# A change to a kernel

A Trainium2 kernel in Tile for eight cores. Each change is traced through the code before it is run; then its result is given, and at the end why.

## The inputs

From the reference program:

~~~python
kernel_name = 'mk_decoder_postln_d1_seqx_r4_336016'
~~~

The reference program's inputs, by name, type and shape, before any split over the cores:

~~~text
x: bfloat16 [16, 256, 512]
ctx_512: bfloat16 [16, 256, 128]
L0_attn_Wq: bfloat16 [3, 512, 512]
L0_attn_Wk: bfloat16 [3, 512, 512]
L0_attn_Wv: bfloat16 [3, 512, 512]
L0_attn_fc_w: bfloat16 [512, 512]
L0_attn_fc_b: bfloat16 [512]
L0_xattn_Wq: bfloat16 [512, 512]
L0_xattn_Wkv_expand: bfloat16 [1024, 128]
L0_xattn_Wout: bfloat16 [512, 512]
L0_ffn_gate_w: bfloat16 [64, 512]
L0_ffn_w_gate: bfloat16 [64, 512, 352]
L0_ffn_w_up: bfloat16 [64, 512, 352]
L0_ffn_w_down: bfloat16 [64, 352, 512]
L0_ffn_sh_gate: bfloat16 [704, 512]
L0_ffn_sh_up: bfloat16 [704, 512]
L0_ffn_sh_down: bfloat16 [512, 704]
~~~

## The kernel

This version passes the check below. Parts that the changes do not touch are left out, as marked.

~~~python
import numpy as np
import concourse.bass as bass
import concourse.tile as tile
from concourse import mybir
from concourse.kernels.custom_comms import mesh
BF = mybir.dt.bfloat16
F16 = mybir.dt.float16
F32 = mybir.dt.float32
U32 = mybir.dt.uint32
ALU = mybir.AluOpType
ACT = mybir.ActivationFunctionType
AX = mybir.AxisListType
RG = [list(range(8))]
CORES = ("core_a", "core_b", "hbm")
H, F, FSH, NE, CAP = 512, 352, 704, 64, 128
def input_shard_spec():
    return {
        "L0_attn_Wq": (None, None, CORES),
        "L0_ffn_w_gate": (CORES, None, None),
        "L0_ffn_w_up": (CORES, None, None),
        "L0_ffn_w_down": (CORES, None, None),
    }
def kernel(tc, ins, outs):
    with tc.sbuf_pool(name="sb", bufs=1) as sb, tc.psum_pool(name="pp", bufs=1) as pp:
        Kern(tc, ins, outs[0], sb, pp).run()
def drain(gen):
    for _ in gen:
        pass
class Kern:
    def __init__(self, tc, ins, out, sb, pp):
        self.tc, self.nc, self.ins, self.out, self.sb, self.pp = tc, tc.nc, ins, out, sb, pp
        nc = tc.nc
        self.V, self.S, self.G, self.T = nc.vector, nc.scalar, nc.gpsimd, nc.tensor
        self.ev = 0
        self.debt = 0.0
        self.ew = {}
        self.filler = iter(())
    def t(self, name, shape, dt, bufs=1, tag=None):
        kw = {} if tag is None else {"tag": tag}
        return self.sb.tile(shape, dt, name=name, bufs=bufs, **kw)
    def k2(self, name, shape, dt):
        return self.t(name, shape, dt, 9, "K2")
    def w4(self, name, shape, dt=BF):
        return self.t(name, shape, dt, 4, "W4")
    def m8(self, name, shape, dt=BF):
        return self.t(name, shape, dt, 4, "M8")
    def big(self, name, shape, dt=BF):
        return self.t(name, shape, dt, 3, "BIG")
    def bank(self):
        return self.pp.tile([128, 512], F32, name="mm", bufs=4)
    def bank2(self):
        return self.pp.tile([128, 2, 512], F32, name="s", bufs=2)
    def main(self, gen):
        for _, slack in gen:
            self.debt += slack
            while self.debt > 0:
                c = next(self.filler, None)
                if c is None:
                    self.debt = 0.0
                    break
                self.debt -= c[0]
    def copy(self, out_, in_):
        self.ev += 1
        if self.ev % 5 in (1, 3):
            self.V.tensor_copy(out=out_, in_=in_)
        else:
            self.S.copy(out=out_, in_=in_)
    def transpose_to(self, dst, blocks):
        dt = blocks[0].dtype
        tp = self.pp.tile([128, 1024], dt, name="tp", bufs=4, tag="mm")
        o = 0
        for s in blocks:
            n, m = s.shape[0], s.shape[1]
            self.T.transpose(tp[0:m, o:o + n], s, (self.ident16 if dt == F16 else self.ident)[0:n, 0:n])
            o += n
        src = tp[0:m, 0:o]
        if len(dst.shape) == 3:
            src = src.rearrange("p (a b) -> p a b", a=dst.shape[1])
        self.copy(dst, src)
    def weight_T(self, dst, nat, nrt=4, nct=4):
        for ct in range(0, nct, 2):
            blocks = [nat[:, rt, c * 128:(c + 1) * 128] for c in (ct, ct + 1) for rt in range(nrt)]
            self.transpose_to(dst[:, ct:ct + 2, :], blocks)
            yield 0.55, 0
    def layernorm(self, src, dst):
        V, G = self.V, self.G
        st = self.t("st", [128, 6], F32, 2)
        V.bn_stats(out=st[:], in_=src)
        mv = self.t("mv", [128, 2], F32, 2)
        V.bn_aggr(out=mv[:], in_=st[:])
        r = self.t("rs", [128, 1], F32, 2)
        G.tensor_scalar(out=r[:], in0=mv[:, 1:2], scalar1=1e-5, scalar2=None, op0=ALU.add)
        G.tensor_tensor(out=r[:], in0=r[:], in1=self.mhalf[:], op=ALU.pow)
        V.tensor_scalar(out=dst, in0=src, scalar1=mv[:, 0:1], scalar2=r[:], op0=ALU.subtract, op1=ALU.mult)
    def run(self):
        nc, tc = self.nc, self.tc
        self.pid = nc.partition_id()
        self.x2all = [nc.dram_tensor(f"x2_all{b}", [2048, H], F16) for b in range(2)]
        self.ytab = [nc.dram_tensor(f"y_tab{b}", [2048 + 128, H], BF) for b in range(2)]
        self.x1, self.x1T, self.x2h, self.x2T, self.wms, self.y = {}, {}, {}, {}, {}, {}
        self.first_loads()
        self.consts()
        drain(self.products())
        drain(self.prep())
        for h in range(3):
            drain(self.scores(0, h))
        self.filler = self.second_half()
        self.zero_table(0)
        ET = mybir.EngineType
        with tc.manual_schedule(engines={ET.PE, ET.Activation, ET.DVE, ET.Pool}):
            self.main(self.attn_out(0))
            self.main(self.xattn(0))
            self.main(self.route(0))
            while not self.ew:
                next(self.filler)
            self.main(self.experts(0))
            drain(self.filler)
            drain(self.final(0, True))
        with tc.If(self.more > 0):
            self.zero_table(1)
            drain(self.route(1))
            drain(self.experts(1))
            drain(self.final(1, True))
    def second_half(self):
        for h in range(3):
            yield from self.scores(1, h)
        yield from self.attn_out(1)
        yield from self.shared_prep()
        self.ew = {e: self.load_expert(e) for e in range(8)}
        yield from self.shared(0)
        yield from self.xattn(1)
        yield from self.shared(1)
        yield from self.final(1, False)
    def zero_table(self, b):
        self.nc.sync.dma_start(out=self.ytab[b][:, :].rearrange("(a p) e -> p a e", p=128), in_=self.zero[:].unsqueeze(1).broadcast_to([128, 17, 512]))
    def consts(self):
        sb, V, G = self.sb, self.V, self.G
        def mk(name, shape, dt, fill):
            x = self.t(name, shape, dt)
            G.memset(x[:], fill)
            return x
        def asel(x, pattern, op, fill, base, cm):
            G.affine_select(out=x[:], in_=x[:], pattern=pattern, compare_op=op, fill=fill, base=base, channel_multiplier=cm)
        self.ident = mk("ident", [128, 128], BF, 1.0)
        asel(self.ident, [[1, 128]], ALU.is_equal, 0.0, 0, -1)
        self.ident16 = self.t("ident16", [128, 128], F16)
        G.tensor_copy(out=self.ident16[:], in_=self.ident[:])
        self.mhalf = mk("mhalf", [128, 1], F32, -0.5)
        self.ones1 = mk("ones1", [1, 128], BF, 1.0)
        self.maskneg = mk("maskneg", [128, 128], F32, 0.0)
        asel(self.maskneg, [[-1, 128]], ALU.is_ge, -1.0e30, 0, 1)
        self.sel = mk("sel", [128, 4, 128], F16, 0.0)
        for i in range(4):
            asel(self.sel, [[1, 4], [0, 128]], ALU.not_equal, 1.0, 32 * i, -1)
        self.triu = mk("triu", [128, 128], BF, 1.0)
        asel(self.triu, [[1, 128]], ALU.is_ge, 0.0, 0, -1)
        self.bsu = mk("bsu", [128, 8, 16], BF, 1.0)
        asel(self.bsu, [[16, 8], [1, 16]], ALU.is_gt, 0.0, 0, -1)
        asel(self.bsu, [[-16, 8], [0, 16]], ALU.is_ge, 0.0, 0, 1)
        self.onesq = mk("onesq", [128, 128], BF, 1.0)
        zero = mk("zero", [128, 512], BF, 0.0)
        def iota(name, n, base, cm, step=1):
            x = self.t(name, [128, n], F32)
            G.iota(x[:], pattern=[[step, n]], base=base, channel_multiplier=cm, allow_small_or_imprecise_dtypes=True)
            return x
        self.iota_c = iota("iota_c", 128, 0, 0)
        self.iota_p = iota("iota_p", 1, 0, 1)
        self.iota_p1 = iota("iota_p1", 1, 1, 1)
        self.dump = iota("dump", 1, 2048, 1)
        memb = mk("memb", [128, 8], F32, 1.0)
        asel(memb, [[-16, 8]], ALU.is_ge, 0.0, 0, 1)
        asel(memb, [[16, 8]], ALU.is_ge, 0.0, 15, -1)
        gb = self.t("gb", [128, 8], F32)
        G.iota(gb[:], pattern=[[-2048, 8]], base=0, channel_multiplier=128, allow_small_or_imprecise_dtypes=True)
        self.gbX = self.t("gbX", [128, 8], BF)
        V.tensor_tensor(out=self.gbX[:], in0=gb[:], in1=memb[:], op=ALU.mult)
        self.par = self.t("par", [128, 2], F32)
        V.tensor_reduce(out=self.par[:], in_=memb[:].rearrange("p (a b) -> p b a", b=2), axis=AX.X, op=ALU.add)
        self.lim = self.t("lim", [128, 2], F32)
        V.tensor_scalar(out=self.lim[:], in0=self.par[:], scalar1=200.0, scalar2=None, op0=ALU.mult)
        self.zero = zero
    def first_loads(self):
        nc, ins, pid = self.nc, self.ins, self.pid
        self.xn = self.t("xn", [128, 2, 2, 512], BF)
        self.Wk = self.big("Wk", [128, 3, 4, 512])
        self.Wqs = self.t("Wqs", [128, 3, 4, 2, 64], BF, tag="hsh")
        for j in range(2):
            for h in range(3):
                (nc.sync if j == 0 else nc.scalar).dma_start(out=self.Wqs[:, h, :, j, :], in_=ins["L0_attn_Wq"][h, :, :].rearrange("(k p) e -> p k e", p=128))
        for h in range(3):
            for j, eng in ((0, nc.sync), (2, nc.scalar)):
                eng.dma_start(out=self.Wk[:, h, j:j + 2, :], in_=ins["L0_attn_Wk"][h, j * 128:(j + 2) * 128, :].rearrange("(k p) e -> p k e", p=128))
            if h == 0:
                for b in range(2):
                    nc.sync.dma_start(out=self.xn[:, b, :, :], in_=ins["x"][bass.ds(pid + 8 * b, 1), :, :].rearrange("o (q p) e -> p (o q) e", p=128))
        self.fcb = self.t("fcb", [1, 512], BF)
        nc.scalar.dma_start(out=self.fcb[:], in_=ins["L0_attn_fc_b"][:].unsqueeze(0))
    def nat(self, src, kt, cols, eng=None):
        w = self.w4("nat", [128, 4, 512])
        ap = w[:].rearrange("p a b -> p (a b)")[:, 0:kt * cols].rearrange("p (a b) -> p a b", a=kt)
        (eng or self.nc.sync).dma_start(out=ap, in_=src.rearrange("(k p) e -> p k e", p=128))
        return ap
    def products(self):
        T, V, S = self.T, self.V, self.S
        self.M = []
        for h in range(3):
            mh = self.k2("mh", [128, 512], BF)
            p = self.bank()
            for k in range(4):
                T.matmul(p[:], self.Wqs[:, h, k, :, :].rearrange("p a e -> p (a e)"), self.Wk[:, h, k, :], start=k == 0, stop=k == 3)
            S.copy(out=mh[:], in_=p[:])
            V.tensor_tensor(out=mh[64:128, :], in0=p[64:128, :], in1=mh[64:128, :], op=ALU.subtract)
            m = self.m8("M", [128, 8, 512])
            mesh.tile_mesh_allgather_device(self.tc, m[:], mh[:], "R p f -> S p R f", replica_groups=RG)
            self.M.append(m)
            yield 1.05, 0
        self.xd = self.m8("xd", [128, 8, 512])
        self.xT = self.t("xT", [128, 4, 512], BF)
        for et in range(0, 4, 2):
            self.transpose_to(self.xT[:, et:et + 2, :], [self.xn[:, b, q, e * 128:(e + 1) * 128] for e in (et, et + 1) for b in range(2) for q in range(2)])
        for r in range(8):
            lo = (r % 2) * 64
            for j in range(2):
                self.copy(self.xd[64 * j:64 * j + 64, r, :], self.xT[lo:lo + 64, r // 2, :])
        self.pT = self.t("pT", [128, 12, 256], F16)
        self.rz = self.t("rz", [128, 12], F32)
    def scores(self, b, h):
        T, V, S, xT = self.T, self.V, self.S, self.xT
        sc = 1.0 / float(np.sqrt(512.0))
        cb = slice(b * 256, (b + 1) * 256)
        yhi, ylo = self.k2("yhi", [128, 4, 256], BF), self.k2("ylo", [128, 4, 256], BF)
        for e2 in range(0, 4, 2):
            p = self.bank()
            for j in range(2):
                c = slice((e2 + j) * 128, (e2 + j + 1) * 128)
                for r in range(8):
                    T.matmul(p[:, j * 256:(j + 1) * 256], self.M[h][:, r, c], self.xd[:, r, cb], start=r == 0, stop=r == 7)
            pv = p[:].rearrange("p (a b) -> p a b", a=2)
            S.copy(out=yhi[:, e2:e2 + 2, :], in_=pv)
            V.tensor_tensor(out=ylo[:, e2:e2 + 2, :], in0=pv, in1=yhi[:, e2:e2 + 2, :], op=ALU.subtract)
            yield 2.1, 0
        p = self.bank()
        for mt in range(2):
            i = 0
            for k in range(4):
                for y in (yhi, ylo):
                    T.matmul(p[:, mt * 256:(mt + 1) * 256], xT[:, k, b * 256 + mt * 128:b * 256 + (mt + 1) * 128], y[:, k, :], start=i == 0, stop=i == 7)
                    i += 1
        idx = (b * 3 + h) * 2
        mx = self.t("mx", [128, 2], F32, 2)
        V.tensor_reduce(out=mx[:], in_=p[:].rearrange("p (m n) -> p m n", m=2), axis=AX.X, op=ALU.max)
        ng = self.t("ng", [128, 2], F32, 2)
        V.tensor_scalar(out=ng[:], in0=mx[:], scalar1=-sc, scalar2=None, op0=ALU.mult)
        z = self.t("zz", [128, 2], F32, 2)
        for mt in range(2):
            S.activation(out=self.pT[:, idx + mt, :], in_=p[:, mt * 256:(mt + 1) * 256], func=ACT.Exp, bias=ng[:, mt:mt + 1], scale=sc, accum_out=z[:, mt:mt + 1])
        z3 = self.t("z3", [128, 2], F32, 2)
        V.tensor_scalar(out=z3[:], in0=z[:], scalar1=3.0, scalar2=None, op0=ALU.mult)
        V.reciprocal(out=self.rz[:, idx:idx + 2], in_=z3[:])
        yield 2.1, 0
    def prep(self):
        nc, ins, pid, T, G = self.nc, self.ins, self.pid, self.T, self.G
        wvn = self.big("wvn", [128, 3, 4, 512])
        for h in range(3):
            nc.scalar.dma_start(out=wvn[:, h, :, :], in_=ins["L0_attn_Wv"][h, :, :].rearrange("(k p) e -> p k e", p=128))
        self.wvT = self.big("wvT", [128, 3, 4, 512])
        for h in range(3):
            yield from self.weight_T(self.wvT[:, h, :, :], wvn[:, h, :, :])
        self.fcT = self.t("fcT", [128, 4, 512], BF)
        yield from self.weight_T(self.fcT, self.nat(ins["L0_attn_fc_w"][:, :], 4, 512))
        wkvT = self.k2("wkvT", [128, 1024], BF)
        n = self.nat(ins["L0_xattn_Wkv_expand"][:, :], 8, 128)
        self.transpose_to(wkvT[:], [n[:, k, :] for k in range(8)])
        cT = self.k2("cT", [128, 512], BF)
        cn = self.k2("cn", [128, 2, 2, 128], BF)
        for b in range(2):
            nc.sync.dma_start(out=cn[:, b, :, :], in_=ins["ctx_512"][bass.ds(pid + 8 * b, 1), :, :].rearrange("o (q p) e -> p (o q) e", p=128))
        self.transpose_to(cT[:], [cn[:, b, q, :] for b in range(2) for q in range(2)])
        self.kT = self.t("kT", [128, 4, 512], F16)
        self.va = self.t("va", [128, 4, 16, 33], F16)
        G.memset(self.va[:], 1.0)
        yield 0.8, 0
        for ot in range(4):
            p = self.bank()
            T.matmul(p[:], wkvT[:, ot * 128:(ot + 1) * 128], cT[:], start=True, stop=True)
            self.copy(self.kT[:, ot, :], p[:])
            p = self.bank()
            T.matmul(p[:], cT[:, ot * 128:(ot + 1) * 128], wkvT[:, 512:1024], start=True, stop=True)
            self.copy(self.va[:, ot, :, 0:32], p[:].rearrange("p (h d) -> p h d", h=16))
            yield 0.5, 0
        self.wqxT = self.t("wqxT", [128, 4, 512], BF)
        yield from self.weight_T(self.wqxT, self.nat(ins["L0_xattn_Wq"][:, :], 4, 512))
        self.woT = self.t("woT", [128, 4, 512], BF)
        yield from self.weight_T(self.woT, self.nat(ins["L0_xattn_Wout"][:, :], 4, 512))
        self.gwT = self.t("gwT", [128, 4, 64], BF)
        gwn = self.k2("gwn", [64, 512], BF)
        nc.sync.dma_start(out=gwn[:], in_=ins["L0_ffn_gate_w"][:, :])
        self.transpose_to(self.gwT[:].rearrange("p a b -> p (a b)"), [gwn[:, ct * 128:(ct + 1) * 128] for ct in range(4)])
        yield 0.3, 0
    def shared_prep(self):
        nc, ins = self.nc, self.ins
        self.sgT = self.t("sgT", [128, 4, 704], BF)
        self.suT = self.t("suT", [128, 4, 704], BF)
        self.sdT = self.t("sdT", [128, 6, 512], BF)
        tail = self.k2("shtail", [64, 2, 512], BF)
        for j, (src, dst) in enumerate(((ins["L0_ffn_sh_gate"], self.sgT), (ins["L0_ffn_sh_up"], self.suT))):
            a = self.nat(src[0:512, :], 4, 512)
            b2 = self.nat(src[512:640, :], 1, 512)
            nc.sync.dma_start(out=tail[:, j, :], in_=src[640:704, :])
            for ct in range(4):
                c = slice(ct * 128, (ct + 1) * 128)
                self.transpose_to(dst[:, ct, :], [a[:, k, c] for k in range(4)] + [b2[:, 0, c], tail[:, j, c]])
                yield 0.45, 0
        sd = ins["L0_ffn_sh_down"]
        a = self.nat(sd[:, 0:512], 4, 512)
        b2 = self.nat(sd[:, 512:704], 4, 192)
        for ft in range(0, 4, 2):
            self.transpose_to(self.sdT[:, ft:ft + 2, :], [a[:, k, f * 128:(f + 1) * 128] for f in (ft, ft + 1) for k in range(4)])
            yield 0.55, 0
        self.transpose_to(self.sdT[:, 4, :], [b2[:, k, 0:128] for k in range(4)])
        self.transpose_to(self.sdT[0:64, 5, :], [b2[:, k, 128:192] for k in range(4)])
        yield 0.55, 0
    def load_expert(self, e):
        nc, ins = self.nc, self.ins
        full = self.m8("ew", [128, 8 * F + 3 * 512])
        w = full[:, 0:8 * F].rearrange("p (a k f) -> p a k f", a=2, k=4)
        wd = full[:, 8 * F:8 * F + 3 * 512].rearrange("p (k f) -> p k f", k=3)
        for j, n in enumerate(("w_gate", "w_up")):
            nc.sync.dma_start(out=w[:, j, :, :], in_=ins["L0_ffn_" + n][e, :, :].rearrange("(k p) f -> p k f", p=128))
        nc.sync.dma_start(out=wd[:, 0:2, :], in_=ins["L0_ffn_w_down"][e, 0:256, :].rearrange("(k p) f -> p k f", p=128))
        nc.sync.dma_start(out=wd[0:96, 2, :], in_=ins["L0_ffn_w_down"][e, 256:352, :])
        return w, wd
    def attn_out(self, b):
        T, V, S, G = self.T, self.V, self.S, self.G
        v2 = self.big("v2", [128, 2, 6, 512])
        vhi, vlo = v2[:, 0, :, :], v2[:, 1, :, :]
        for h in range(3):
            for mt in range(2):
                idx, j = (b * 3 + h) * 2 + mt, h * 2 + mt
                p = self.bank()
                for k in range(4):
                    T.matmul(p[:], self.xT[:, k, b * 256 + mt * 128:b * 256 + (mt + 1) * 128], self.wvT[:, h, k, :], start=k == 0, stop=k == 3)
                S.activation(out=vhi[:, j, :], in_=p[:], func=ACT.Copy, scale=self.rz[:, idx:idx + 1])
                V.scalar_tensor_tensor(out=vlo[:, j, :], in0=p[:], scalar=self.rz[:, idx:idx + 1], in1=vhi[:, j, :], op0=ALU.mult, op1=ALU.subtract)
                yield 1.05, 0
        ahi = self.k2("ahi", [128, 4, 256], BF)
        alo = self.k2("alo", [128, 4, 256], BF)
        for dt in range(0, 4, 2):
            p = self.bank()
            for jj in range(2):
                i = 0
                for j in range(6):
                    for v in (vhi, vlo):
                        T.matmul(p[:, jj * 256:(jj + 1) * 256], v[:, j, (dt + jj) * 128:(dt + jj + 1) * 128], self.pT[:, b * 6 + j, :], start=i == 0, stop=i == 11)
                        i += 1
            pv = p[:].rearrange("p (a b) -> p a b", a=2)
            S.copy(out=ahi[:, dt:dt + 2, :], in_=pv)
            V.tensor_tensor(out=alo[:, dt:dt + 2, :], in0=pv, in1=ahi[:, dt:dt + 2, :], op=ALU.subtract)
            yield 3.1, 0
        x1 = self.x1[b] = self.t("x1", [128, 2, 512], F32, bufs=2)
        x1b = self.k2("x1b", [128, 2, 512], F16)
        x1T = self.x1T[b] = self.k2("x1T", [128, 4, 256], F16)
        for q in range(2):
            p = self.bank()
            T.matmul(p[:], self.ident[:], self.xn[:, b, q, :], start=True, stop=False)
            T.matmul(p[:], self.ones1[:], self.fcb[:], start=False, stop=False)
            i = 0
            for k in range(4):
                for a in (ahi, alo):
                    T.matmul(p[:], a[:, k, q * 128:(q + 1) * 128], self.fcT[:, k, :], start=False, stop=i == 7)
                    i += 1
            self.layernorm(p[:], x1[:, q, :])
            G.tensor_copy(out=x1b[:, q, :], in_=x1[:, q, :])
            yield 2.6, 0.5 + 2.5 * q
        self.transpose_to(x1T[:], [x1b[:, q, et * 128:(et + 1) * 128] for et in range(4) for q in range(2)])
        yield 0.55, 1
    def xattn(self, b):
        T, V, S, G = self.T, self.V, self.S, self.G
        sc2 = 1.0 / float(np.sqrt(32.0))
        kT, va, x1T, x1 = self.kT, self.va, self.x1T[b], self.x1[b]
        kc = b * 256
        qT = self.k2("qT", [128, 4, 256], F16)
        for ot in range(0, 4, 2):
            p = self.bank()
            for o in (ot, ot + 1):
                for k in range(4):
                    T.matmul(p[:, (o - ot) * 256:(o - ot + 1) * 256], self.wqxT[:, k, o * 128:(o + 1) * 128], x1T[:, k, :], start=k == 0, stop=k == 3)
            self.copy(qT[:, ot:ot + 2, :], p[:].rearrange("p (a b) -> p a b", a=2))
            yield 1.05, 0.3
        nmx = self.t("nmx", [128, 2, 4, 32], F16, 2)
        G.memset(nmx[:], 0.0)
        for hg in range(4):
            for ip in range(2):
                s = self.bank2()
                for j in range(2):
                    r = slice(32 * (2 * ip + j), 32 * (2 * ip + j) + 32)
                    T.matmul(s[:, j, 0:128], qT[r, hg, 0:128], kT[r, hg, kc:kc + 128], start=True, stop=True)
                    T.matmul(s[:, j, 128:384], qT[r, hg, 128:256], kT[r, hg, kc:kc + 256], start=True, stop=True)
                for lo in (0, 256):
                    V.tensor_tensor(out=s[:, :, lo:lo + 128], in0=s[:, :, lo:lo + 128], in1=self.maskneg[:].unsqueeze(1).broadcast_to([128, 2, 128]), op=ALU.add)
                mx = self.t("mx2", [128, 2, 2], F32, 2)
                V.tensor_reduce(out=mx[:, 0, :], in_=s[:, :, 0:128], axis=AX.X, op=ALU.max)
                V.tensor_reduce(out=mx[:, 1, :], in_=s[:, :, 128:384], axis=AX.X, op=ALU.max)
                V.tensor_scalar(out=nmx[:, :, 2 * ip:2 * ip + 2, hg], in0=mx[:], scalar1=-1.0, scalar2=None, op0=ALU.mult)
                yield 1.6, 1.4
        nmT = self.t("nmT", [128, 2, 128], F16, 2)
        self.transpose_to(nmT[:].rearrange("p a b -> p (a b)"), [nmx[:, q, :, :].rearrange("p a b -> p (a b)") for q in range(2)])
        nmb = nmT[:].rearrange("p a q -> p (a q)")
        P = self.big("P", [128, 4, 4, 384], F16)
# ... lines 410 to 425 left out
        for hh in range(2):
            for q in range(2):
                ob = self.bank()
                o = ob[:, 0:264].rearrange("p (a d) -> p a d", a=8)
                for j in range(8):
                    hd = hh * 8 + j
                    hg, i = hd // 4, hd % 4
                    if q == 0:
                        T.matmul(o[:, j, :], P[:, hg, i, 0:128], va[:, 2 * b, hd, :], start=True, stop=True)
                    else:
                        T.matmul(o[:, j, :], P[:, hg, i, 128:256], va[:, 2 * b, hd, :], start=True, stop=False)
                        T.matmul(o[:, j, :], P[:, hg, i, 256:384], va[:, 2 * b + 1, hd, :], start=False, stop=True)
                rzx = self.t("rzx", [128, 8, 1], F32, 2)
                V.reciprocal(out=rzx[:], in_=o[:, :, 32:33])
                V.tensor_tensor(out=o_sb[:, q, hh * 256:(hh + 1) * 256].rearrange("p (a d) -> p a d", a=8), in0=o[:, :, 0:32], in1=rzx[:].broadcast_to([128, 8, 32]), op=ALU.mult)
                yield 0.8, 0.5
        oT = self.k2("oT", [128, 4, 256], F16)
        self.transpose_to(oT[:], [o_sb[:, q, et * 128:(et + 1) * 128] for et in range(4) for q in range(2)])
        yield 0.55, 1
        x2h = self.x2h[b] = self.k2("x2h", [128, 2, 512], F16)
        x2l = self.k2("x2l", [128, 2, 512], F16)
        for q in range(2):
            p = self.bank()
            for k in range(4):
                T.matmul(p[:], oT[:, k, q * 128:(q + 1) * 128], self.woT[:, k, :], start=k == 0, stop=k == 3)
            V.tensor_tensor(out=x1[:, q, :], in0=p[:], in1=x1[:, q, :], op=ALU.add)
            self.layernorm(x1[:, q, :], x1[:, q, :])
            S.copy(out=x2h[:, q, :], in_=x1[:, q, :])
            V.tensor_tensor(out=x2l[:, q, :], in0=x1[:, q, :], in1=x2h[:, q, :], op=ALU.subtract)
            yield 1.5, 1 + 2 * q
        x2T = self.x2T[b] = self.t("x2T", [128, 4, 256], F16, bufs=2)
        x2lT = self.k2("x2lT", [128, 4, 256], F16)
        self.transpose_to(x2T[:], [x2h[:, q, et * 128:(et + 1) * 128] for et in range(4) for q in range(2)])
        self.transpose_to(x2lT[:], [x2l[:, q, et * 128:(et + 1) * 128] for et in range(4) for q in range(2)])
        yield 1.1, 0.8
        wms = self.wms[b] = self.t("wms", [128, 2, 64], BF, 2)
        for n in range(2):
            p = self.bank()
            i = 0
            for k in range(4):
                for xx in (x2T, x2lT):
                    T.matmul(p[:, 0:64], xx[:, k, n * 128:(n + 1) * 128], self.gwT[:, k, :], start=i == 0, stop=i == 7)
                    i += 1
            lg = self.t("lg", [128, 64], F32, 2)
            V.tensor_copy(out=lg[:], in_=p[:, 0:64])
            m8 = self.t("m8", [128, 8], F32, 2)
            V.max(out=m8[:], in_=lg[:])
            nm = self.t("nm", [128, 1], F32, 2)
# ... lines 474 to 485 left out
    def route(self, b):
        T, V, S, G, tc = self.T, self.V, self.S, self.G, self.tc
# ... lines 488 to 492 left out
        V.tensor_copy(out=wo[:].rearrange("p e g -> p g e"), in_=wma[:].rearrange("p r (q e) -> p (r q) e", q=2)[:, :, bass.ds(self.nc.vector.partition_id() * 8, 8)])
        wflat = wo[:].rearrange("p e g -> p (e g)")
        msk = self.t("msk", [128, 128], BF)
        V.tensor_scalar(out=msk[:], in0=wflat, scalar1=0.0, scalar2=None, op0=ALU.is_ge)
        wr = self.t("wr", [128, 128], BF)
        V.tensor_scalar(out=wr[:], in0=wflat, scalar1=0.0, scalar2=None, op0=ALU.max)
# ... lines 499 to 503 left out
        V.tensor_copy(out=tot[:], in_=p[:, 127:128])
        T.matmul(p[:, 384:385], self.bsu[:].rearrange("p a b -> p (a b)"), tot[:], start=True, stop=True)
        cnt = self.t("cnt", [128, 8], F32, 2)
        V.tensor_reduce(out=cnt[:], in_=p[:, 256:384].rearrange("p (e g) -> p e g", e=8), axis=AX.X, op=ALU.add)
        oex = self.t("oex", [128, 1], F32)
        V.tensor_copy(out=oex[:], in_=p[:, 384:385])
        oin = self.t("oin", [128, 1], F32)
        V.tensor_tensor(out=oin[:], in0=oex[:], in1=tot[:], op=ALU.add)
# ... lines 512 to 517 left out
        A = self.t("A", [128, 128], F32)
        V.tensor_scalar(out=A[:], in0=self.iota_c[:], scalar1=oex[:], scalar2=None, op0=ALU.is_ge)
        oh = self.t("oh", [128, 128], BF)
        V.scalar_tensor_tensor(out=oh[:], in0=self.iota_c[:], scalar=oin[:], in1=A[:], op0=ALU.is_lt, op1=ALU.mult)
# ... lines 522 to 524 left out
        V.tensor_copy(out=base[:], in_=pb[:, 0:8])
# ... lines 526 to 543 left out
        V.tensor_tensor(out=idf[:], in0=tl[:], in1=base[:], op=ALU.add)
        vld = self.t("vld", [128, 8], F32)
        V.tensor_scalar(out=vld[:], in0=cnt[:], scalar1=self.iota_p[:], scalar2=None, op0=ALU.is_gt)
# ... lines 547 to 553 left out
        V.tensor_scalar(out=dm[:], in0=idf[:], scalar1=self.dump[:], scalar2=None, op0=ALU.subtract)
        V.tensor_tensor(out=dm[:], in0=dm[:], in1=vld[:], op=ALU.mult)
        V.tensor_scalar(out=dm[:], in0=dm[:], scalar1=self.dump[:], scalar2=None, op0=ALU.add)
        ids_s = self.t("ids_s", [128, 8], U32, 2)
        ids_g = self.t("ids_g", [128, 8], U32, 2)
        V.tensor_copy(out=ids_s[:], in_=dm[:])
        V.tensor_scalar(out=idf[:], in0=idf[:], scalar1=2047.0, scalar2=None, op0=ALU.min)
        V.tensor_copy(out=ids_g[:], in_=idf[:])
# ... lines 562 to 565 left out
    def remaining(self, wma):
        T, V, nc = self.T, self.V, self.nc
        am = self.k2("am", [128, 1024], BF)
        V.tensor_scalar(out=am[:], in0=wma[:].rearrange("p r f -> p (r f)"), scalar1=0.0, scalar2=None, op0=ALU.is_ge)
        c2 = self.t("c2", [128, 2, 64], F32)
        for j in range(2):
            p = self.bank()
            T.matmul(p[:], self.onesq[:], am[:, j * 512:(j + 1) * 512], start=True, stop=True)
            V.tensor_reduce(out=c2[:, j, :], in_=p[:].rearrange("p (t e) -> p e t", e=64), axis=AX.X, op=ALU.add)
        call = self.t("call", [128, 64], F32)
        V.tensor_tensor(out=call[:], in0=c2[:, 0, :], in1=c2[:, 1, :], op=ALU.add)
        mn = self.t("mn", [128, 1], F32)
        V.tensor_reduce(out=mn[:], in_=call[:], axis=AX.X, op=ALU.min)
        fl = self.t("fl", [128, 1], U32)
        V.tensor_scalar(out=fl[:], in0=mn[:], scalar1=float(CAP), scalar2=None, op0=ALU.is_lt)
        self.more = nc.values_load(fl[0:1, 0:1], min_val=0, max_val=1)
    def shared(self, b):
        T, V, S = self.T, self.V, self.S
        x2T, x2f = self.x2T[b], self.x1[b]
        hsh = self.t("hsh", [128, 6, 256], BF)
        for ft in range(6):
            m = 128 if ft < 5 else 64
            p = self.bank()
            for j, w in enumerate((self.sgT, self.suT)):
                for k in range(4):
                    T.matmul(p[0:m, j * 256:(j + 1) * 256], w[:, k, ft * 128:ft * 128 + m], x2T[:, k, :], start=k == 0, stop=k == 3)
            self.silu_mul(hsh[0:m, ft, :], p[0:m, 0:256], p[0:m, 256:512], [m, 256])
            yield 1.05, 0
        for q in range(2):
            p = self.bank()
            for ft in range(6):
                m = 128 if ft < 5 else 64
                T.matmul(p[:], hsh[0:m, ft, q * 128:(q + 1) * 128], self.sdT[0:m, ft, :], start=ft == 0, stop=ft == 5)
            V.tensor_tensor(out=x2f[:, q, :], in0=p[:], in1=x2f[:, q, :], op=ALU.add)
            yield 1.6, 0
    def silu_mul(self, out_, g, u, shape):
        V, S = self.V, self.S
        n = int(np.prod(shape[1:]))
        th = self.t("th", [128, 384], F16, 2)[0:shape[0], 0:n]
        t2 = self.t("t2", [128, 384], F32, 2)[0:shape[0], 0:n]
        if len(shape) == 3:
            th = th.rearrange("p (a b) -> p a b", a=shape[1])
            t2 = t2.rearrange("p (a b) -> p a b", a=shape[1])
        S.activation(out=th, in_=g, func=ACT.Tanh, scale=0.5)
        V.scalar_tensor_tensor(out=t2, in0=th, scalar=1.0, in1=g, op0=ALU.add, op1=ALU.mult)
        V.scalar_tensor_tensor(out=out_, in0=t2, scalar=0.5, in1=u, op0=ALU.mult, op1=ALU.mult)
    def experts(self, b):
        T, V, S, G, tc = self.T, self.V, self.S, self.G, self.tc
        ids_g, ids_s, wsel = self.lists
        xgs = {}
        def gather(e):
            xgs[e] = self.t("xg", [128, 512], F16, 4)
            G.indirect_dma_start(out=xgs[e][:], out_offset=None, in_=self.x2all[b][:, :], in_offset=bass.IndirectOffsetOnAxis(ap=ids_g[:, e:e + 1], axis=0))
        for e in range(4):
            gather(e)
# ... lines 621 to 656 left out
        T, V, tc = self.T, self.V, self.tc
# ... lines 658 to 672 left out
~~~

## The check

Each version is built for the chip and then run in the instruction-level simulator with its race detector on. The run must end, and the outputs must be finite and agree with the reference within bounds. A version can fail by a data race, a semaphore race, a deadlock, NaN or inf, wrong values, a read of memory that it has not written, or a refusal by the build. The simulator fills memory that was never written with NaN and refuses most reads of bytes that still belong to an earlier tile. Tile gives a tile its slot at its first write; tiles of one tag take their slots in the order in which the code first writes them, while other ready work may be reordered; a deadlock over slots is found when the kernel is built.

## Change 1, to the kernel above

~~~diff
--- before.py
+++ after.py
@@ -16,6 +16,14 @@
 def input_shard_spec():
     return {
         "L0_attn_Wq": (None, None, CORES),
+        "L0_attn_Wv": (None, CORES, None),
+        "L0_attn_fc_w": (CORES, None),
+        "L0_xattn_Wq": (CORES, None),
+        "L0_xattn_Wkv_expand": (CORES, None),
+        "L0_xattn_Wout": (CORES, None),
+        "L0_ffn_sh_gate": (CORES, None),
+        "L0_ffn_sh_up": (CORES, None),
+        "L0_ffn_sh_down": (CORES, None),
         "L0_ffn_w_gate": (CORES, None, None),
         "L0_ffn_w_up": (CORES, None, None),
         "L0_ffn_w_down": (CORES, None, None),
@@ -40,10 +48,8 @@
         return self.sb.tile(shape, dt, name=name, bufs=bufs, **kw)
     def k2(self, name, shape, dt):
         return self.t(name, shape, dt, 9, "K2")
-    def w4(self, name, shape, dt=BF):
-        return self.t(name, shape, dt, 4, "W4")
     def m8(self, name, shape, dt=BF):
-        return self.t(name, shape, dt, 4, "M8")
+        return self.t(name, shape, dt, 5, "M8")
     def big(self, name, shape, dt=BF):
         return self.t(name, shape, dt, 3, "BIG")
     def bank(self):
@@ -70,18 +76,13 @@
         tp = self.pp.tile([128, 1024], dt, name="tp", bufs=4, tag="mm")
         o = 0
         for s in blocks:
-            n, m = s.shape[0], s.shape[1]
+            n, m = s.shape[0], int(np.prod(s.shape[1:]))
             self.T.transpose(tp[0:m, o:o + n], s, (self.ident16 if dt == F16 else self.ident)[0:n, 0:n])
             o += n
         src = tp[0:m, 0:o]
         if len(dst.shape) == 3:
             src = src.rearrange("p (a b) -> p a b", a=dst.shape[1])
         self.copy(dst, src)
-    def weight_T(self, dst, nat, nrt=4, nct=4):
-        for ct in range(0, nct, 2):
-            blocks = [nat[:, rt, c * 128:(c + 1) * 128] for c in (ct, ct + 1) for rt in range(nrt)]
-            self.transpose_to(dst[:, ct:ct + 2, :], blocks)
-            yield 0.55, 0
     def layernorm(self, src, dst):
         V, G = self.V, self.G
         st = self.t("st", [128, 6], F32, 2)
@@ -99,11 +100,17 @@
         self.ytab = [nc.dram_tensor(f"y_tab{b}", [2048 + 128, H], BF) for b in range(2)]
         self.x1, self.x1T, self.x2h, self.x2T, self.wms, self.y = {}, {}, {}, {}, {}, {}
         self.first_loads()
-        self.consts()
+        cs = self.consts()
+        next(cs)
+        self.transposed_x()
         drain(self.products())
-        drain(self.prep())
+        self.weights()
+        drain(cs)
+        self.context()
         for h in range(3):
             drain(self.scores(0, h))
+        drain(self.keys())
+        drain(self.relay())
         self.filler = self.second_half()
         self.zero_table(0)
         ET = mybir.EngineType
@@ -125,7 +132,6 @@
         for h in range(3):
             yield from self.scores(1, h)
         yield from self.attn_out(1)
-        yield from self.shared_prep()
         self.ew = {e: self.load_expert(e) for e in range(8)}
         yield from self.shared(0)
         yield from self.xattn(1)
@@ -143,6 +149,7 @@
             G.affine_select(out=x[:], in_=x[:], pattern=pattern, compare_op=op, fill=fill, base=base, channel_multiplier=cm)
         self.ident = mk("ident", [128, 128], BF, 1.0)
         asel(self.ident, [[1, 128]], ALU.is_equal, 0.0, 0, -1)
+        yield 0, 0
         self.ident16 = self.t("ident16", [128, 128], F16)
         G.tensor_copy(out=self.ident16[:], in_=self.ident[:])
         self.mhalf = mk("mhalf", [128, 1], F32, -0.5)
@@ -193,13 +200,56 @@
             if h == 0:
                 for b in range(2):
                     nc.sync.dma_start(out=self.xn[:, b, :, :], in_=ins["x"][bass.ds(pid + 8 * b, 1), :, :].rearrange("o (q p) e -> p (o q) e", p=128))
+        wn = self.big("wn", [128, 3 * 512 + 5 * 512 + 704 + 128])
+        o = 0
+        self.wn = {}
+        for n, rows, cols, src in (
+            ("v0", 64, 512, ins["L0_attn_Wv"][0, :, :]), ("v1", 64, 512, ins["L0_attn_Wv"][1, :, :]), ("v2", 64, 512, ins["L0_attn_Wv"][2, :, :]),
+            ("fc", 64, 512, ins["L0_attn_fc_w"][:, :]), ("xq", 64, 512, ins["L0_xattn_Wq"][:, :]), ("xo", 64, 512, ins["L0_xattn_Wout"][:, :]),
+            ("kv", 128, 128, ins["L0_xattn_Wkv_expand"][:, :]), ("sg", 88, 512, ins["L0_ffn_sh_gate"][:, :]), ("su", 88, 512, ins["L0_ffn_sh_up"][:, :]),
+            ("sd", 64, 704, ins["L0_ffn_sh_down"][:, :]),
+        ):
+            self.wn[n] = wn[0:rows, o:o + cols]
+            nc.scalar.dma_start(out=self.wn[n], in_=src)
+            o += cols
+        self.cn = self.k2("cn", [128, 2, 2, 128], BF)
+        for b in range(2):
+            nc.sync.dma_start(out=self.cn[:, b, :, :], in_=ins["ctx_512"][bass.ds(pid + 8 * b, 1), :, :].rearrange("o (q p) e -> p (o q) e", p=128))
+        self.gwn = self.k2("gwn", [64, 512], BF)
+        nc.sync.dma_start(out=self.gwn[:], in_=ins["L0_ffn_gate_w"][:, :])
         self.fcb = self.t("fcb", [1, 512], BF)
         nc.scalar.dma_start(out=self.fcb[:], in_=ins["L0_attn_fc_b"][:].unsqueeze(0))
-    def nat(self, src, kt, cols, eng=None):
-        w = self.w4("nat", [128, 4, 512])
-        ap = w[:].rearrange("p a b -> p (a b)")[:, 0:kt * cols].rearrange("p (a b) -> p a b", a=kt)
-        (eng or self.nc.sync).dma_start(out=ap, in_=src.rearrange("(k p) e -> p k e", p=128))
-        return ap
+    def transposed_x(self):
+        self.xd = self.m8("xd", [128, 8, 512])
+        self.xT = self.t("xT", [128, 4, 512], BF)
+        for et in range(0, 4, 2):
+            self.transpose_to(self.xT[:, et:et + 2, :], [self.xn[:, b, q, e * 128:(e + 1) * 128] for e in (et, et + 1) for b in range(2) for q in range(2)])
+        xx = self.m8("xx", [128, 4, 8, 2, 64])
+        for t in range(4):
+            src = self.xn[:, t // 2, t % 2, :].rearrange("p (r e) -> p r e", r=8).unsqueeze(2).broadcast_to([128, 8, 2, 64])
+            (self.V if t % 2 else self.G).tensor_copy(out=xx[:, t, :, :, :], in_=src)
+        for r in range(0, 8, 2):
+            self.transpose_to(self.xd[:, r:r + 2, :], [xx[:, t, r0, :, :].rearrange("p a e -> p (a e)") for r0 in (r, r + 1) for t in range(4)])
+    def weights(self):
+        tc, G, wn = self.tc, self.G, self.wn
+        stg = self.big("stg", [128, 768 + 896 + 1088])
+        g1, g2, g3 = stg[:, 0:768], stg[:, 768:1664], stg[:, 1664:2752]
+        blk = lambda n: [wn[n][:, k * 128:(k + 1) * 128] for k in range(4)]
+        gather = lambda dst, src: mesh.tile_mesh_allgather_device(tc, dst[:], src, "R p f -> S p R f", replica_groups=RG)
+        self.transpose_to(g1, blk("v0") + blk("v1") + blk("v2"))
+        self.wv = self.big("wv", [128, 8, 768])
+        gather(self.wv, g1)
+        self.transpose_to(g2, blk("fc") + blk("xq") + blk("xo") + [wn["kv"]])
+        self.w2 = self.t("w2all", [128, 8, 896], BF)
+        gather(self.w2, g2)
+        G.memset(g3[:, 704 + 320:1088], 0.0)
+        self.transpose_to(g3[:, 0:704], blk("sg") + blk("su"))
+        self.transpose_to(g3[:, 704:704 + 320], [wn["sd"][:, 128 * t:128 * t + 128] for t in range(5)])
+        self.transpose_to(g3[0:64, 704 + 320:1088], [wn["sd"][:, 640:704]])
+        self.w3 = self.big("w3", [128, 8, 704])
+        gather(self.w3, g3[:, 0:704])
+        self.sd = self.t("sd", [128, 8, 384], BF)
+        gather(self.sd, g3[:, 704:1088])
     def products(self):
         T, V, S = self.T, self.V, self.S
         self.M = []
@@ -214,14 +264,6 @@
             mesh.tile_mesh_allgather_device(self.tc, m[:], mh[:], "R p f -> S p R f", replica_groups=RG)
             self.M.append(m)
             yield 1.05, 0
-        self.xd = self.m8("xd", [128, 8, 512])
-        self.xT = self.t("xT", [128, 4, 512], BF)
-        for et in range(0, 4, 2):
-            self.transpose_to(self.xT[:, et:et + 2, :], [self.xn[:, b, q, e * 128:(e + 1) * 128] for e in (et, et + 1) for b in range(2) for q in range(2)])
-        for r in range(8):
-            lo = (r % 2) * 64
-            for j in range(2):
-                self.copy(self.xd[64 * j:64 * j + 64, r, :], self.xT[lo:lo + 64, r // 2, :])
         self.pT = self.t("pT", [128, 12, 256], F16)
         self.rz = self.t("rz", [128, 12], F32)
     def scores(self, b, h):
@@ -258,68 +300,33 @@
         V.tensor_scalar(out=z3[:], in0=z[:], scalar1=3.0, scalar2=None, op0=ALU.mult)
         V.reciprocal(out=self.rz[:, idx:idx + 2], in_=z3[:])
         yield 2.1, 0
-    def prep(self):
-        nc, ins, pid, T, G = self.nc, self.ins, self.pid, self.T, self.G
-        wvn = self.big("wvn", [128, 3, 4, 512])
-        for h in range(3):
-            nc.scalar.dma_start(out=wvn[:, h, :, :], in_=ins["L0_attn_Wv"][h, :, :].rearrange("(k p) e -> p k e", p=128))
-        self.wvT = self.big("wvT", [128, 3, 4, 512])
-        for h in range(3):
-            yield from self.weight_T(self.wvT[:, h, :, :], wvn[:, h, :, :])
-        self.fcT = self.t("fcT", [128, 4, 512], BF)
-        yield from self.weight_T(self.fcT, self.nat(ins["L0_attn_fc_w"][:, :], 4, 512))
-        wkvT = self.k2("wkvT", [128, 1024], BF)
-        n = self.nat(ins["L0_xattn_Wkv_expand"][:, :], 8, 128)
-        self.transpose_to(wkvT[:], [n[:, k, :] for k in range(8)])
+    def context(self):
+        T, G = self.T, self.G
         cT = self.k2("cT", [128, 512], BF)
-        cn = self.k2("cn", [128, 2, 2, 128], BF)
-        for b in range(2):
-            nc.sync.dma_start(out=cn[:, b, :, :], in_=ins["ctx_512"][bass.ds(pid + 8 * b, 1), :, :].rearrange("o (q p) e -> p (o q) e", p=128))
-        self.transpose_to(cT[:], [cn[:, b, q, :] for b in range(2) for q in range(2)])
+        self.transpose_to(cT[:], [self.cn[:, b, q, :] for b in range(2) for q in range(2)])
+        self.gwT = self.t("gwT", [128, 4, 64], BF)
+        self.transpose_to(self.gwT[:].rearrange("p a b -> p (a b)"), [self.gwn[:, ct * 128:(ct + 1) * 128] for ct in range(4)])
         self.kT = self.t("kT", [128, 4, 512], F16)
         self.va = self.t("va", [128, 4, 16, 33], F16)
         G.memset(self.va[:], 1.0)
-        yield 0.8, 0
+        self.cT = cT
+    def keys(self):
+        T, w2, cT = self.T, self.w2, self.cT
+        self.wqT = self.t("wqT", [128, 4, 8, 64], BF)
+        self.V.tensor_copy(out=self.wqT[:], in_=w2[:, :, 256:512].rearrange("p r (k e) -> p k r e", k=4))
         for ot in range(4):
             p = self.bank()
-            T.matmul(p[:], wkvT[:, ot * 128:(ot + 1) * 128], cT[:], start=True, stop=True)
+            T.matmul(p[:], w2[:, ot, 768:896], cT[:], start=True, stop=True)
             self.copy(self.kT[:, ot, :], p[:])
             p = self.bank()
-            T.matmul(p[:], cT[:, ot * 128:(ot + 1) * 128], wkvT[:, 512:1024], start=True, stop=True)
+            T.matmul(p[:], cT[:, ot * 128:(ot + 1) * 128], w2[:, 4:8, 768:896], start=True, stop=True)
             self.copy(self.va[:, ot, :, 0:32], p[:].rearrange("p (h d) -> p h d", h=16))
             yield 0.5, 0
-        self.wqxT = self.t("wqxT", [128, 4, 512], BF)
-        yield from self.weight_T(self.wqxT, self.nat(ins["L0_xattn_Wq"][:, :], 4, 512))
-        self.woT = self.t("woT", [128, 4, 512], BF)
-        yield from self.weight_T(self.woT, self.nat(ins["L0_xattn_Wout"][:, :], 4, 512))
-        self.gwT = self.t("gwT", [128, 4, 64], BF)
-        gwn = self.k2("gwn", [64, 512], BF)
-        nc.sync.dma_start(out=gwn[:], in_=ins["L0_ffn_gate_w"][:, :])
-        self.transpose_to(self.gwT[:].rearrange("p a b -> p (a b)"), [gwn[:, ct * 128:(ct + 1) * 128] for ct in range(4)])
-        yield 0.3, 0
-    def shared_prep(self):
-        nc, ins = self.nc, self.ins
-        self.sgT = self.t("sgT", [128, 4, 704], BF)
-        self.suT = self.t("suT", [128, 4, 704], BF)
-        self.sdT = self.t("sdT", [128, 6, 512], BF)
-        tail = self.k2("shtail", [64, 2, 512], BF)
-        for j, (src, dst) in enumerate(((ins["L0_ffn_sh_gate"], self.sgT), (ins["L0_ffn_sh_up"], self.suT))):
-            a = self.nat(src[0:512, :], 4, 512)
-            b2 = self.nat(src[512:640, :], 1, 512)
-            nc.sync.dma_start(out=tail[:, j, :], in_=src[640:704, :])
-            for ct in range(4):
-                c = slice(ct * 128, (ct + 1) * 128)
-                self.transpose_to(dst[:, ct, :], [a[:, k, c] for k in range(4)] + [b2[:, 0, c], tail[:, j, c]])
-                yield 0.45, 0
-        sd = ins["L0_ffn_sh_down"]
-        a = self.nat(sd[:, 0:512], 4, 512)
-        b2 = self.nat(sd[:, 512:704], 4, 192)
-        for ft in range(0, 4, 2):
-            self.transpose_to(self.sdT[:, ft:ft + 2, :], [a[:, k, f * 128:(f + 1) * 128] for f in (ft, ft + 1) for k in range(4)])
-            yield 0.55, 0
-        self.transpose_to(self.sdT[:, 4, :], [b2[:, k, 0:128] for k in range(4)])
-        self.transpose_to(self.sdT[0:64, 5, :], [b2[:, k, 128:192] for k in range(4)])
-        yield 0.55, 0
+    def relay(self):
+        self.sgu = self.t("sgu", [128, 8, 8, 88], BF)
+        for j in range(8):
+            (self.G if j % 4 else self.V).tensor_copy(out=self.sgu[:, j, :, :], in_=self.w3[:, :, j * 88:(j + 1) * 88])
+            yield 0.3, 0
     def load_expert(self, e):
         nc, ins = self.nc, self.ins
         full = self.m8("ew", [128, 8 * F + 3 * 512])
@@ -339,7 +346,7 @@
                 idx, j = (b * 3 + h) * 2 + mt, h * 2 + mt
                 p = self.bank()
                 for k in range(4):
-                    T.matmul(p[:], self.xT[:, k, b * 256 + mt * 128:b * 256 + (mt + 1) * 128], self.wvT[:, h, k, :], start=k == 0, stop=k == 3)
+                    T.matmul(p[:], self.xT[:, k, b * 256 + mt * 128:b * 256 + (mt + 1) * 128], self.wv[:, :, (h * 4 + k) * 64:(h * 4 + k + 1) * 64], start=k == 0, stop=k == 3)
                 S.activation(out=vhi[:, j, :], in_=p[:], func=ACT.Copy, scale=self.rz[:, idx:idx + 1])
                 V.scalar_tensor_tensor(out=vlo[:, j, :], in0=p[:], scalar=self.rz[:, idx:idx + 1], in1=vhi[:, j, :], op0=ALU.mult, op1=ALU.subtract)
                 yield 1.05, 0
@@ -367,7 +374,7 @@
             i = 0
             for k in range(4):
                 for a in (ahi, alo):
-                    T.matmul(p[:], a[:, k, q * 128:(q + 1) * 128], self.fcT[:, k, :], start=False, stop=i == 7)
+                    T.matmul(p[:], a[:, k, q * 128:(q + 1) * 128], self.w2[:, :, k * 64:(k + 1) * 64], start=False, stop=i == 7)
                     i += 1
             self.layernorm(p[:], x1[:, q, :])
             G.tensor_copy(out=x1b[:, q, :], in_=x1[:, q, :])
@@ -384,7 +391,7 @@
             p = self.bank()
             for o in (ot, ot + 1):
                 for k in range(4):
-                    T.matmul(p[:, (o - ot) * 256:(o - ot + 1) * 256], self.wqxT[:, k, o * 128:(o + 1) * 128], x1T[:, k, :], start=k == 0, stop=k == 3)
+                    T.matmul(p[:, (o - ot) * 256:(o - ot + 1) * 256], self.wqT[:, k, 2 * o:2 * o + 2, :].rearrange("p r e -> p (r e)"), x1T[:, k, :], start=k == 0, stop=k == 3)
             self.copy(qT[:, ot:ot + 2, :], p[:].rearrange("p (a b) -> p a b", a=2))
             yield 1.05, 0.3
         nmx = self.t("nmx", [128, 2, 4, 32], F16, 2)
@@ -447,7 +454,7 @@
         for q in range(2):
             p = self.bank()
             for k in range(4):
-                T.matmul(p[:], oT[:, k, q * 128:(q + 1) * 128], self.woT[:, k, :], start=k == 0, stop=k == 3)
+                T.matmul(p[:], oT[:, k, q * 128:(q + 1) * 128], self.w2[:, :, 512 + k * 64:512 + (k + 1) * 64], start=k == 0, stop=k == 3)
             V.tensor_tensor(out=x1[:, q, :], in0=p[:], in1=x1[:, q, :], op=ALU.add)
             self.layernorm(x1[:, q, :], x1[:, q, :])
             S.copy(out=x2h[:, q, :], in_=x1[:, q, :])
@@ -586,16 +593,17 @@
         for ft in range(6):
             m = 128 if ft < 5 else 64
             p = self.bank()
-            for j, w in enumerate((self.sgT, self.suT)):
+            for j in range(2):
                 for k in range(4):
-                    T.matmul(p[0:m, j * 256:(j + 1) * 256], w[:, k, ft * 128:ft * 128 + m], x2T[:, k, :], start=k == 0, stop=k == 3)
+                    w = self.sgu[:, j * 4 + k, :, :].rearrange("p r f -> p (r f)")
+                    T.matmul(p[0:m, j * 256:(j + 1) * 256], w[:, ft * 128:ft * 128 + m], x2T[:, k, :], start=k == 0, stop=k == 3)
             self.silu_mul(hsh[0:m, ft, :], p[0:m, 0:256], p[0:m, 256:512], [m, 256])
             yield 1.05, 0
         for q in range(2):
             p = self.bank()
             for ft in range(6):
                 m = 128 if ft < 5 else 64
-                T.matmul(p[:], hsh[0:m, ft, q * 128:(q + 1) * 128], self.sdT[0:m, ft, :], start=ft == 0, stop=ft == 5)
+                T.matmul(p[:], hsh[0:m, ft, q * 128:(q + 1) * 128], self.sd[0:m, :, ft * 64:(ft + 1) * 64], start=ft == 0, stop=ft == 5)
             V.tensor_tensor(out=x2f[:, q, :], in0=p[:], in1=x2f[:, q, :], op=ALU.add)
             yield 1.6, 0
     def silu_mul(self, out_, g, u, shape):
~~~

### Trace

1. Hunks in order.
- `input_shard_spec`: eight weights become sharded over the cores.
- `w4`, `nat` and `weight_T` go, and tag W4 with them. M8 goes from 4 to 5 slots.
- `transpose_to`: `m` becomes the product of the free dims.
- `run`: `consts` becomes a generator split after `ident`. New calls are `transposed_x`, `weights`, `context`, `keys` and `relay`. `shared_prep` leaves the filler.
- `first_loads`: BIG tile `wn`, K2 tiles `cn` and `gwn`.
- `transposed_x`: `xd` is built through M8 tile `xx`.
- `weights`: BIG tiles `stg`, `wv`, `w3`; own tags `w2all` and `sd`; four allgathers.
- `keys` and `relay`: `wqT` and `sgu`.
- Matmuls in attn_out, xattn and shared read the gathered tiles.

2. Shard shapes and `wn` offsets. Wv's 512 rows over 8 give 64; fc, xq and xo also 64; kv 1024/8 = 128; gate and up 704/8 = 88; down 512/8 = 64 rows of 704. Offsets: v0 0, v1 512, v2 1024, fc 1536, xq 2048, xo 2560, kv 3072, sg 3200, su 3712, sd 4224, end 4928. The declared width 3·512+5·512+704+128 is 4928. Each block reads only rows 0:rows, which its own DMA wrote, so unwritten rows 64..127 are never touched. Shard order equals rank order, since the passing code already pairs Wq's shards with gather rank R through `xd`'s r.

3. Is `ident` written before the first transpose? `next(cs)` runs `mk("ident")` and its `asel`, then yields; `transposed_x` follows. `weights` runs before `drain(cs)`, but its blocks are BF, and the conditional touches `ident16` only for F16. `mhalf`, `va`'s users, masks and `zero` come after `drain(cs)`. `products` needs no constant.

4. `xd` values. Old: partition 64j+p', index r, token = x[token, 64r+p']. New: `xx[tok,t,r,a,e]` = x feature 64r+e for both a. For r=0: blocks (r0=0, t=0..3), (r0=1, t=0..3), eight of 128 columns, 1024 in all, exactly `tp`'s width (2 KiB, one bank). The destination splits into 2×512 with token t·128+n, and t=2b+q matches `xT`'s order. Last trip r=6 covers 6 and 7. `xx` is all written: t=0,2 by GpSimd and t=1,3 by VectorE, SBUF to SBUF.

5. `weights` transposes. g1: 12 blocks of [64,128], 768 columns, `ident[0:64,0:64]`. g2: 12·64+128 = 896. g3 first part: 8·88 = 704; second: 5·64 = 320, landing at 704..1023; third: [64,64] into rows 0:64 of 1024..1087. Rows 64..127 there would be unwritten, but `G.memset(g3[:, 704 + 320:1088], 0.0)` covers all 128 first and Tile orders the overlap. The PSUM page warns that 2-byte transposes write in 4-byte pairs; the counts 64, 88 and 128 are even and every offset is a multiple of 4 bytes, so each element lands where named.

6. Layout of each consumer.
- `wv[p,R,(h*4+k)*64+e]` is row 64R+e, column 128k+p of head h. The matmul slice [128,8,64] streams 512 outputs in order R,e: the old `wvT[:,h,k,:]`.
- `w2`: fc at 0..255, xq 256..511, xo 512..767, kv 768..895. fc uses k·64, xo 512+k·64, both right.
- `wqT` rearranges xq to k,r,e; `2*o:2*o+2` gives rows 128o..128o+127.
- kv: rank ot is rows 128ot.., so keys are ranks 0..3 and values 4:8.
- `sgu[:,j,R,f]`: j=0..3 gate, 4..7 up; flattened 704, ft=5 reads 640..703.
- `sd`: ft·64+e over eight ranks, last ft with m=64.

7. Are the 3-D moving operands legal against a 2-D `p[:]`? Each keeps partition as dim 0 and later dims as element steps in the row, which the Trainium skill's SBUF page requires. Counts are 512 on both sides, one bank. A builder check on equal rank is not visible; stationary operands are flattened where they needed it. A residue of doubt stays.

8. BIG, three slots. Wk, wn and stg fill them. `wv` needs one: Wk ends with `products`, which does not need `wv`. `w3` needs another: wn's last reader is the `wn["sd"][:, 640:704]` transpose, coded before `gather(self.w3, ...)`, so wn frees. g3 stays live in stg through the `sd` gather and then frees. `w3` is last read in `relay`, drained before attn_out. Afterwards `wv` holds one slot until attn_out(1), as `wvT` did, leaving two for v2 and P.

9. M8, five slots: xx, xd, M0, M1, M2, no waiting. `ew` 0 takes xx's slot; the next ones need M and xd, whose last readers are scores(1), emitted earlier in the filler. The rest wait on experts as before, with one slot more.

10. K2, nine slots. cn, gwn, three mh and cT make six; cT now lives across scores(0). cn and gwn end in `context`, mh in the gathers. The scores' pairs recycle, since yhi and ylo depend on no later K2 tile. `keys` needs cT and w2 only. No cycle appears.

11. Space in bytes per partition. Removed: W4 16384, fcT, wqxT and woT 12288, sgT and suT 11264, sdT 6144: 46080. Added: w2 14336, sd 6144, wqT 4096, sgu 11264, one M8 slot 8704: 44544. The net is 1536 less. BIG's maximum stays 12288 (`wv` exactly that).

12. Does the shorter filler reach `shared(0)` before `self.x2T[0]` exists? Filler cost before it: scores(1) 3·6.3 = 18.9, attn_out(1) 6.3+6.2+5.2+0.55 = 18.25; 37.15 in all, formerly 42.4. Slack spent before x2T[0]: attn_out(0) 0.5+3+1 = 4.5; xattn(0) 0.6+11.2+2+1+4 = 18.8. That is 23.3 plus whatever the omitted lines 410–425 yield. They would have to add nearly 14 to cause a KeyError. That section is left out and cannot be counted.

13. Removed parts: `shared_prep` carried only Tile-tracked work, so no explicit wait is lost. New GpSimd work in `relay` and `xx` touches SBUF only. Several more gathers run; Tile orders their sources and destinations, and the inner handshake of the mesh helper is unseen.

14. Weighing: indices, shapes, slots and space all close. The riskiest new access is `w3`'s remote write into a reused BIG slot, closed by wn's last transposes preceding `gather(self.w3, g3[:, 0:704])`. Remaining doubts are the filler's margin and the builder's view of 3-D moving operands. The forecast is a pass.

Verdict before the run: it passes the check (chance of passing: 79 in 100).

### Result

The version passed the check.

## Why change 1 passed

A near version deadlocked:

~~~text
concourse.bass_interp.DeadlockException: Deadlock detected!
Tile ew_1673 (needed by I-1674, InstDMACopy from kernel.py::334) is waiting for a slot of tag 'M8' of pool 'sb' (bufs=5); all of that tag's slots are held by ew_1648, ew_1653, ew_1658, ew_1663, ew_1668.
Tile v2_1144 (needed by I-1150, InstActivation from kernel.py::348) is waiting for a slot of tag 'BIG' of pool 'sb' (bufs=3); all of that tag's slots are held by P_1084, w3_325, wv_275.
Tile s_1181 (needed by I-1182, InstMatmult from kernel.py::422) is waiting for a slot of tag 's' (without tag= or offset=, a tile's tag is its name) of pool 'pp' (bufs=2); all of that tag's slots are held by s_1152, s_1171.
[cut]
~~~

From that version to this one:

~~~diff
--- before.py
+++ after.py
@@ -111,4 +111,5 @@
             drain(self.scores(0, h))
         drain(self.keys())
+        drain(self.relay())
         self.filler = self.second_half()
         self.zero_table(0)
@@ -132,8 +133,4 @@
             yield from self.scores(1, h)
         yield from self.attn_out(1)
-        self.sgu = self.t("sgu", [128, 8, 8, 88], BF)
-        for j in range(8):
-            (self.G if j % 2 else self.V).tensor_copy(out=self.sgu[:, j, :, :], in_=self.w3[:, :, j * 88:(j + 1) * 88])
-            yield 0.3, 0
         self.ew = {e: self.load_expert(e) for e in range(8)}
         yield from self.shared(0)
@@ -326,4 +323,9 @@
             self.copy(self.va[:, ot, :, 0:32], p[:].rearrange("p (h d) -> p h d", h=16))
             yield 0.5, 0
+    def relay(self):
+        self.sgu = self.t("sgu", [128, 8, 8, 88], BF)
+        for j in range(8):
+            (self.G if j % 4 else self.V).tensor_copy(out=self.sgu[:, j, :, :], in_=self.w3[:, :, j * 88:(j + 1) * 88])
+            yield 0.3, 0
     def load_expert(self, e):
         nc, ins = self.nc, self.ins
~~~

BIG has three slots, and the easiest place to break is `v2` of `attn_out(1)`. By then `P` of `xattn(0)` holds one slot, and `wv` holds another because `attn_out(1)` still reads it. The third is free only if `w3` has had its last read. `drain(self.relay())` runs in `run` before `self.filler` is set and before `manual_schedule`, so `w3` is copied into `sgu` first.

The near version did that copy in `second_half`, after `attn_out(1)`. Its message fits: `v2_1144`, needed by I-1150, waits on BIG, held by `P_1084`, `w3_325` and `wv_275`. `w3` could be released only by copies coded after the `v2` that waits, and `wv` only by `attn_out(1)` itself.

`P` could be released only by later work of `xattn(0)`. Likely that work sits behind I-1150 in the fixed ACT order of `manual_schedule`, since `s_1181` (I-1182) waits too; the lines that fill and read `P` are partly left out. The `ew_1673` wait on M8 is likely a consequence, as five loaded experts wait for experts that never run.

The message fits the rule that a tile keeps its slot until its last reader: it names the holders, and the printed code shows which of their readers come later. The deadlock arose in building, so no program reached a chip.

The trace in hindsight. The forecast was right. Step 8 decided it: "`w3` is last read in `relay`, drained before attn_out", which leaves two BIG slots beside `wv`. It did not say that a later read would close a cycle under `manual_schedule`, and step 14 named the `w3` write into `wn`'s old slot as the riskiest access instead of the release of `w3`.

Recounted: 4928 columns, 46080 against 44544 bytes, and 37.15 filler cost against 23.3 printed slack.

The pass settles for this build the two doubts left open: 3-D moving operands against a 2-D `p[:]` (step 7) and the filler margin (step 12), which rested on left-out lines. Step 13 left the mesh helper's handshake unseen; the race detector reported nothing there.

To carry over. When a staged tile shares a rotating tag with tiles written inside a fixed engine order, check that its last read is coded before the first write that needs its slot; here the `w3` copies had to come before `v2` of `attn_out(1)`.
